# A change to a kernel

A Trainium2 kernel in raw Bass. Each change is traced through the code before it is run; then its result is given, and at the end why.

## The inputs

From the reference program:

~~~python
kernel_name = 'mk_gnn_preln_d1_gnn_r8_3d1fe4'
_drawn_inputs = setup_inputs
def setup_inputs(seed: int=0):
    np.random.seed(seed)
    _w = jnp.asarray
    def _rec_inputs():
        import jax
        import jax.numpy as jnp
        _gk = jax.random.key(seed)
        x = -0.0002117 + 1 * jax.random.normal(jax.random.fold_in(_gk, 1), (12500, 256), jnp.float32)
        src = jax.random.randint(jax.random.fold_in(_gk, 2), (200000,), 0, 12500, jnp.int32)
        dst = jax.random.randint(jax.random.fold_in(_gk, 3), (200000,), 0, 12500, jnp.int32)
        _o = jnp.argsort(dst, stable=True)
        src = src[_o]
        dst = dst[_o]
        return (x, src, dst)
    x, src, dst = _rec_inputs()
    def _L0_gnn_setup():
        import jax, jax.numpy as jnp
        import numpy as np
        N = 12500
        D = 256
        E = 37500
        BN_EPS = 1e-05
        def _batchnorm(x, gamma, beta):
            mean = jnp.mean(x, axis=0)
            var = jnp.var(x, axis=0)
            return (x - mean) * jax.lax.rsqrt(var + BN_EPS) * gamma + beta
        key = jax.random.key(seed)
        ks = jax.random.split(key, 8)
        h = jax.random.normal(ks[0], (N, D), dtype=jnp.float32)
        edge_index = jax.random.randint(ks[1], (2, E), 0, N, dtype=jnp.int64)
        W1 = jax.random.normal(ks[2], (D, 2 * D), dtype=jnp.float32) / np.sqrt(D)
        b1 = jnp.zeros((2 * D,), dtype=jnp.float32)
        g1 = jnp.ones((2 * D,), dtype=jnp.float32)
        bt1 = jnp.zeros((2 * D,), dtype=jnp.float32)
        W2 = jax.random.normal(ks[3], (2 * D, D), dtype=jnp.float32) / np.sqrt(2 * D)
        b2 = jnp.zeros((D,), dtype=jnp.float32)
        g2 = jnp.ones((D,), dtype=jnp.float32)
        bt2 = jnp.zeros((D,), dtype=jnp.float32)
        eps_gin = jnp.zeros((), dtype=jnp.float32)
        return {'h': h, 'edge_index': edge_index, 'W1': W1, 'b1': b1, 'g1': g1, 'bt1': bt1, 'W2': W2, 'b2': b2, 'g2': g2, 'bt2': bt2, 'eps_gin': eps_gin}
    _L0_gnn_all = _L0_gnn_setup()
    _L0_gnn_in = {k: v for k, v in _L0_gnn_all.items() if k in ('W1', 'b1', 'g1', 'bt1', 'W2', 'b2', 'g2', 'bt2', 'eps_gin')}
    del _L0_gnn_all
    return {'x': x, 'src': src, 'dst': dst, 'L0_gnn_W1': _L0_gnn_in['W1'], 'L0_gnn_b1': _L0_gnn_in['b1'], 'L0_gnn_g1': _L0_gnn_in['g1'], 'L0_gnn_bt1': _L0_gnn_in['bt1'], 'L0_gnn_W2': _L0_gnn_in['W2'], 'L0_gnn_b2': _L0_gnn_in['b2'], 'L0_gnn_g2': _L0_gnn_in['g2'], 'L0_gnn_bt2': _L0_gnn_in['bt2'], 'L0_gnn_eps_gin': _L0_gnn_in['eps_gin']}
def setup_inputs(seed=0):
    import zlib
    import numpy as np
    out = dict(_drawn_inputs(seed))
    spreads = {'L0_gnn_b1': (0.0, 0.8),
     'L0_gnn_g1': (1.0, 0.2),
     'L0_gnn_bt1': (0.0, 0.302),
     'L0_gnn_b2': (0.0, 0.8),
     'L0_gnn_g2': (1.0, 0.2),
     'L0_gnn_bt2': (0.0, 0.1)}
    factors = {}
    for name, (base, spread) in spreads.items():
        noise = np.random.default_rng([zlib.crc32(name.encode()), seed]).standard_normal(out[name].shape)
        drawn = base * np.exp(spread * noise) if base else spread * noise
        out[name] = jnp.asarray(drawn.astype(out[name].dtype))
    for name, factor in factors.items():
        out[name] = (out[name] * factor).astype(out[name].dtype)
    return out
~~~

## The kernel

This version passes the check below. Parts that the changes do not touch are left out, as marked.

~~~python
import concourse.bass as bass
from concourse import mybir
from contextlib import ExitStack
P = 128
D = 256
F = 512
DB, FB = D // P, F // P
GT = 4
GI = 4
SLOTS = GT * GI
W = 96
LN_EPS = BN_EPS = 1e-5
# ... lines 13 to 19 stand in the diff
    f32, i32 = mybir.dt.float32, mybir.dt.int32
    ALU = mybir.AluOpType
    ACT = mybir.ActivationFunctionType
    X = mybir.AxisListType.X
    N, E = x.shape[0], src.shape[0]
    NI = ceil(E, P * SLOTS)
    NT = ceil(N, P)
# ... lines 27 to 32 stand in the diff
    REDGE = E % P
    NZ = NT * P + W
    GW = max(w for w in range(1, BANK + 1) if N % w == 0)
    NW = N // GW
    LAG = 2
    NQF, NQ = N // QN, ceil(N, QN)
    TAILN = N - NQF * QN
    ctx = ExitStack()
    with ctx:
        def sb(name, shape, dt=f32):
            return ctx.enter_context(nc.sbuf_tensor(name, shape, dt))
        def sem(name):
            return ctx.enter_context(nc.semaphore(name))
        t_dram = nc.dram_tensor("t_and_h_T", (NT, P, (FB + DB) * P), f32, kind="Internal").ap()
        aggT = sb("aggT", [P, DB, NZ])
        ring = sb("ring", [P, (SLOTS + 2 * GT) * D])
        rows = ring[:, 0:SLOTS * D].rearrange("p (s d) -> p s d", d=D)
        hrow = ring[:, SLOTS * D:].rearrange("p (b s d) -> p b s d", b=2, d=D)
        tin = ring[:, 0:2 * Q * FB * P].rearrange("p (b c f n) -> p b c f n", b=2, c=Q, n=P)
        rl = ring[:, 0:2 * DB * QN].rearrange("p (b f n) -> p b f n", b=2, n=QN)
        work = sb("work", [P, 8192])
# ... lines 54 to 60 stand in the diff
        g_dst = work[:, 1600:1601]
        g_stat, g_mv, g_nb = work[:, 1610:1616], work[:, 1620:1622], work[:, 1624:1625]
        g_idx = work[:, 1632:1633].bitcast(i32)
        HW = Q * DB * P
        tables = sb("tables", [P, max(2 * EB * P + NE, 2 * HW)])
        src_i = tables[:, 0:EB * P].bitcast(i32)
        dst_f = tables[:, EB * P:2 * EB * P]
# ... lines 68 to 82 stand in the diff
        b2T, g2T, bt2T = prmT[:, 12:14], prmT[:, 14:16], prmT[:, 16:18]
        eps1 = sb("eps1", [P, 1])
        chk = sb("chk", [P, 4])
        flag_f = sb("flag_f", [1, 1])
        flag = sb("flag", [1, 1], i32)
# ... lines 88 to 105 stand in the diff
        tmp1 = sb("tmp1", [P, FB])
        mv2 = sb("mv2", [P, DB, 2])
        sc2 = sb("sc2", [P, DB])
        sh2 = sb("sh2", [P, DB])
        tmp2 = sb("tmp2", [P, DB])
# ... lines 111 to 117 stand in the diff
        c_ps = [[ps[:, 2 * b + f, :] for f in range(DB)] for b in (0, 1)]
# ... lines 119 to 124 stand in the diff
        s_base, s_pre, s_flagT, s_flag = sem("s_base"), sem("s_pre"), sem("s_flagT"), sem("s_flag")
        s_gd, s_gi, s_gr, s_gs, s_gh, s_gm, s_gp, s_gv, s_gq, s_gend = (
            sem(n) for n in ("s_gd", "s_gi", "s_gr", "s_gs", "s_gh", "s_gm", "s_gp", "s_gv", "s_gq", "s_gend"))
        s_idx = sem("s_idx")
# ... lines 129 to 137 stand in the diff
        s_u, s_c, s_y, s_yst = sem("s_u"), sem("s_c"), sem("s_y"), sem("s_yst")
        s_x = [sem(f"s_x{b}") for b in range(XR)]
# ... lines 140 to 149 stand in the diff
            if n > first:
                with eng.Fori(first, n) as i:
                    body(i)
        def chunks(eng, un, n_full, body, tail):
            rounds = n_full // un
            def round_(r):
                for k in range(un):
                    body(r * un + k, k, r)
            if rounds:
                over(eng, 1, rounds, round_)
            for q in range(rounds * un, n_full):
                body(q, q % un, q // un)
            if TAILN:
                tail(n_full, n_full % un, n_full // un)
# ... lines 164 to 175 stand in the diff
                                 ).then_inc(s_tab[n], 16)
                if REDGE:
                    at += RROWS * P
# ... lines 179 to 181 left out
            for a in (b1, g1, bt1, b2, g2, bt2):
                k = a.shape[0] // P
                sp.dma_start(prm[r:r + k, :], a.rearrange("(r c) -> r c", c=P)).then_inc(s_prm, 16)
                r += k
            sp.dma_start(eps1[:, :], eps_gin.partition_broadcast(P)).then_inc(s_prm, 16)
# ... lines 187 to 230 stand in the diff
            full = NQF // XR
            if full > 1:
                with sp.Fori(1, full) as r:
# ... lines 234 to 239 left out
        def _(pool):
            nc.gpsimd.memset(tab_i[0][:, EB - 1, :], 0).then_inc(s_pad, 1)
            nc.gpsimd.memset(tab_i[1][:, EB - 1, :], N).then_inc(s_pad, 1)
            nc.gpsimd.memset(ident[:, :], 0.0).then_inc(s_ident, 1)
# ... lines 244 to 262 stand in the diff
                            in_offset=bass.IndirectOffsetOnAxis(ap=idx[:, s:s + 1], axis=0)).then_inc(s_rows[j], 16)
            gather(0)
            pool.wait_ge(s_flag, 1)
            ok = pool.value_load(flag[0:1, 0:1], min_val=0, max_val=1)
# ... lines 267 to 282 stand in the diff
        @block.vector
        def _(dve):
            V = nc.vector
            def partial_moments(rows_of, stats, s_stats):
                for r, o in zip(rows_of, stats):
                    last = V.bn_stats(o, r)
                last.then_inc(s_stats, 1)
            def moments(stats, mean_var, s_stats, s_mean, v):
                wait_apart(dve, s_stats, v)
                for o, m in zip(stats, mean_var):
                    last = V.bn_aggr(m, o)
                last.then_inc(s_mean, 1)
# ... lines 295 to 299 left out
            done = [0]
            def own(instruction):
# ... lines 302 to 332 stand in the diff
            own(V.tensor_copy(prmT[:, :], misc_ps[:, BANK - 18:BANK]))
            own(V.tensor_scalar(eps1[:, :], eps1[:, :], 1.0, None, ALU.add))
            dve.wait_ge(s_flagT, 2)
            own(V.tensor_reduce(flag_f[:, :], ps[0:1, 7, 0:P], X, ALU.min))
# ... lines 337 to 347 stand in the diff
                    V.tensor_copy(g_dst, dst_f[:, bass.ds(t, 1)]).then_inc(s_gd, 1)
                    dve.wait_ge(s_gr, 16 * t + 16)
                    V.bn_stats(g_stat, g_row).then_inc(s_gd, 1)
                    wait_apart(dve, s_gd, own + 2)
                    V.bn_aggr(g_mv, g_stat).then_inc(s_gv, 1)
                    dve.wait_ge(s_gq, t + 1)
                    V.reciprocal(g_mv[:, 1:2], g_mv[:, 1:2]).then_inc(s_gd, 1)
                    dve.wait_ge(s_gd, own + 3)
                    V.scalar_tensor_tensor(g_nb, g_mv[:, 0:1], -1.0, g_mv[:, 1:2], ALU.mult, ALU.mult).then_inc(s_gs, 1)
                    dve.wait_ge(s_gh, t + 1)
                    V.memset(g_nb, 0.0).then_inc(s_gd, 1)
                    with dve.Fori(0, NW) as w:
                        n = t * NW + w
                        dve.wait_ge(s_gd, own + 4 + 2 * w)
                        V.tensor_tensor(g_sel, g_iota, g_dst.to_broadcast([P, GW]), ALU.is_equal).then_inc(s_gm, 1)
                        dve.wait_ge(s_gm, n + 1)
                        V.tensor_scalar(g_dst, g_dst, float(-GW), None, ALU.add).then_inc(s_gd, 1)
# ... lines 365 to 381 stand in the diff
                r = j % 2
                scale_and_shift(mv[:, r, :, 0], mv[:, r, :, 1], nb[:, r, :], s_sd, s_rstd, s_st, i * GI + j + 1)
            def selection(i, j):
                g = i * GI + j
                V.tensor_tensor(sel[:, j % 2, :, :],
                                rel[:, bass.ds(g * GT, GT)].unsqueeze(2).to_broadcast([P, GT, W]),
                                iota_w[:, :].unsqueeze(1).to_broadcast([P, GT, W]), ALU.is_equal).then_inc(s_sel, 1)
            def next_rows(i, j):
# ... lines 390 to 398 stand in the diff
            def statistics_node_tile(c, n=P):
                dve.wait_ge(s_xt, 16 * c + 16)
                partial_moments([xt[0:n, :]], [xst[0:n, :]], s_xbn)
            def mean_and_var_node_tile(c, n=P):
# ... lines 403 to 453 stand in the diff
                    last = V.bn_aggr(mean_var[:, f, :], stats_[:, f, :])
                last.then_inc(s_own, 1)
# ... lines 456 to 458 left out
                V.tensor_tensor(scale[:, :], tmp[:, :], gT, ALU.mult).then_inc(s_own, 1)
                dve.wait_ge(s_own, 3)
                V.tensor_tensor(tmp[:, :], mean_var[:, :, 0], scale[:, :], ALU.mult).then_inc(s_own, 1)
                dve.wait_ge(s_own, 4)
                V.tensor_tensor(shift[:, :], btT, tmp[:, :], ALU.subtract).then_inc(s_own, 1)
            batch_norm(st1, mv1, g1T, bt1T, sc1, sh1, tmp1, FB, s_bn1, s_root1, s_tst, NT)
            def y_chunk(q, k, r, n=QN):
                dve.wait_ge(s_hin[k], 16 * r + 16)
                dve.wait_ge(s_c, q + 1)
                tiles = ceil(n, P)
                for f in range(DB):
                    for a, b, t0, t1 in (((0, n, 0, tiles),) if n % P == 0 else
# ... lines 471 to 474 left out
                        last = V.scalar_tensor_tensor(
# ... lines 476 to 478 left out
                last.then_inc(s_y, 1)
                dve.wait_ge(s_y, q + 1)
                for f in range(DB):
                    last = V.bn_stats(st2[:, f, bass.ds(q * 6, 6)], aggT[:, f, bass.ds(q * QN, n)])
                last.then_inc(s_yst, 1)
            chunks(dve, 4, NQF, y_chunk, lambda q, k, r: y_chunk(q, k, r, TAILN))
            batch_norm(st2, mv2, g2T, bt2T, sc2, sh2, tmp2, DB, s_bn2, s_root2, s_yst, NQ)
# ... lines 486 to 504 stand in the diff
                    S.activation(g_h, g_row, ACT.Relu, bias=g_nb, scale=g_mv[:, 1:2]).then_inc(s_gh, 1)
                act.wait_ge(s_gend, 2)
            def root(i, j):
                act.wait_ge(s_mv, i * GI + j + 1)
                var = mv[:, j % 2, :, 1]
                S.activation(var, var, ACT.Sqrt, bias=LN_EPS).then_inc(s_sd, 1)
            def root_node_tile(c, n=P):
                act.wait_ge(s_xmv, c + 1)
                S.activation(xmv[0:n, 1:2], xmv[0:n, 1:2], ACT.Sqrt, bias=LN_EPS).then_inc(s_xsd, 1)
# ... lines 514 to 520 stand in the diff
                                        bias=nb[:, r, k:k + 1], scale=mv[:, r, k, 1:2])
# ... lines 522 to 562 stand in the diff
            batch_root(mv1, tmp1, s_bn1, s_root1)
# ... lines 564 to 570 stand in the diff
                                        tin[:, k % 2, 0:tiles, f, :], ACT.Relu, bias=sh1[:, f:f + 1],
                                        scale=sc1[:, f:f + 1])
                last.then_inc(s_u, 1)
            chunks(act, 4, NQF, relu1, lambda q, k, r: relu1(q, k, r, ceil(TAILN, P)))
# ... lines 575 to 581 stand in the diff
                                        bias=sh2[:, f:f + 1], scale=sc2[:, f:f + 1])
                last.then_inc(s_rl, 1)
            chunks(act, XR, NQF, relu2, lambda q, k, r: relu2(q, k, r, TAILN))
        @block.tensor
# ... lines 586 to 611 stand in the diff
                        for f in range(DB):
                            last = T.matmul(g_ps[:, f, 0:GW], g_h[:, f * P:(f + 1) * P], g_sel, start=True, stop=True)
                        last.then_inc(s_gp, 1)
                pe.wait_ge(s_gend, 2)
            def aggregate(i, j):
# ... lines 617 to 623 stand in the diff
                        last = T.matmul(agg_ps[r][:, f, :], hrow[:, r, k, f * P:(f + 1) * P], sel[:, r, k, :],
                                        start=k == 0, stop=k == GT - 1)
# ... lines 626 to 662 stand in the diff
                        last = T.matmul(c_ps[k % 2][m][:, 0:n], W2s[:, f, m * P:(m + 1) * P], u[:, k % 2, f, 0:n],
                                        start=f == 0, stop=f == FB - 1)
                last.then_inc(s_c, 1)
# ... lines 666 to 672 stand in the diff
                        at = (m % 2) * D + f * P
                        last = T.transpose(o_ps[k % 2][0:n // 4, m // 2, at:at + P], rl[:, k % 2, f, m:n:4],
                                           ident[:, :])
                last.then_inc(s_oT, 1)
# ... lines 677 to 695 left out
~~~

## The check

Each version is built for the chip and then run in the instruction-level simulator with its race detector on. The run must end, and the outputs must be finite and agree with the reference within bounds. A version can fail by a data race, a semaphore race, a deadlock, NaN or inf, wrong values, a read of memory that it has not written, or a refusal by the build. The simulator fills memory that was never written with NaN and refuses most reads of bytes that still belong to an earlier tile.

## Change 1, to the kernel above

~~~diff
--- before.py
+++ after.py
@@ -13,7 +13,7 @@
 BANK = 512
 Q = 4
 QN = Q * P
-XR = 4
+XR = 8
 def ceil(a, b):
     return -(-a // b)
 def build(nc, x, src, dst, W1, b1, g1, bt1, W2, b2, g2, bt2, eps_gin, out):
@@ -27,6 +27,8 @@
     assert NI == NT and NI >= 4 and N % 4 == 0 and NI * GI <= BANK
     LASTN = N - P * (NT - 1)
     NG, NE = NI * GI, NI * SLOTS
+    TILES = ceil(E, P)
+    GROUPS = ceil(TILES, GT)
     EB = ceil(NE, P)
     FULLB = E // (P * P)
     RROWS = E // P - FULLB * P
@@ -54,7 +56,15 @@
         tab_i = [work[:, n * EB * P:(n + 1) * EB * P].bitcast(i32).rearrange("p (b e) -> p b e", e=P) for n in (0, 1)]
         tab_f = [work[:, (2 + n) * EB * P:(3 + n) * EB * P].rearrange("p (b e) -> p b e", e=P) for n in (0, 1)]
         u = work[:, 0:4096].rearrange("p (b f n) -> p b f n", b=2, n=QN)
-        xo = work[:, 4096:8192].rearrange("p (b k d) -> p b k d", b=XR, d=D)
+        n_sts, n_w1, n_sel, n_tb, n_zt = FB * NT * 6, DB * F, 2 * GT * W, FB * P, DB * P
+        ONCE = [n_sts, n_w1, n_sel, n_tb, n_zt, D, D, DB * P]
+        X2 = 384
+        assert DB * NQ * 6 <= X2
+        once = sb("once", [P, max(sum(ONCE), X2 + (XR - 4) * Q * D)])
+        piece = [once[:, sum(ONCE[:n]):sum(ONCE[:n + 1])] for n in range(len(ONCE))]
+        xo = [a.rearrange("p (k d) -> p k d", d=D) for a in
+              [work[:, 4096 + b * Q * D:4096 + (b + 1) * Q * D] for b in range(4)]
+              + [once[:, X2 + b * Q * D:X2 + (b + 1) * Q * D] for b in range(XR - 4)]]
         g_row, g_h = work[:, 0:D], work[:, D:2 * D]
         g_sel = work[:, 2 * D:2 * D + GW]
         g_iota = work[:, 1024:1024 + GW]
@@ -68,15 +78,18 @@
         rel = tables[:, 2 * EB * P:2 * EB * P + NE]
         hin = [a.rearrange("p (c f n) -> p c f n", c=Q, n=P) for a in
                (ring[:, 4 * HW:5 * HW], ring[:, 5 * HW:6 * HW], tables[:, 0:HW], tables[:, HW:2 * HW])]
-        rel_g = rel[:, :].rearrange("p (g k) -> p g k", k=GT)
+        rel_g = rel.rearrange("p (g k) -> p g k", k=GT)
         idx = sb("idx", [P, SLOTS], i32)
-        base_f = sb("base_f", [P, NG])
         base_i = sb("base_i", [1, NG], i32)
-        sched = sb("sched", [P, NG], i32)
-        sel = sb("sel", [P, 2, GT, W])
+        sel = piece[2].rearrange("p (b k w) -> p b k w", b=2, w=W)
+        early_ = ring[:, SLOTS * D:]
+        first_i = early_[0:SLOTS, 0:P].bitcast(i32)
+        first_f = early_[0:SLOTS, P:2 * P]
+        row0 = early_[:, 2 * P:3 * P]
+        base_f = early_[:, 512:512 + NG]
+        sched = early_[:, 1024:1024 + NG].bitcast(i32)
         iota_w = sb("iota_w", [P, W])
         ident = sb("ident", [P, P])
-        row0 = sb("row0", [P, P])
         prm = sb("prm", [18, P])
         prmT = sb("prmT", [P, 18])
         b1T, g1T, bt1T = prmT[:, 0:4], prmT[:, 4:8], prmT[:, 8:12]
@@ -88,18 +101,18 @@
         st = sb("st", [P, 2, GT, 6])
         mv = sb("mv", [P, 2, GT, 2])
         nb = sb("nb", [P, 2, GT])
-        xt = sb("xt", [P, D])
+        xt = piece[5]
         xst = sb("xst", [P, 6])
         xmv = sb("xmv", [P, 2])
         xnb = sb("xnb", [P, 1])
-        hx = sb("hx", [P, D])
-        zt = sb("zt", [P, DB, P])
-        tb = sb("tb", [P, FB + DB, P])
-        W1s = sb("W1s", [P, DB, F])
+        hx = piece[6]
+        hTs = piece[7].rearrange("p (f n) -> p f n", n=P)
+        zt = [a.rearrange("p (f n) -> p f n", n=P) for a in (piece[4], work[:, 7168:7168 + n_zt])]
+        tb = [a.rearrange("p (f n) -> p f n", n=P) for a in (piece[3], work[:, 7424:7424 + n_tb])]
+        W1s = piece[1].rearrange("p (k n) -> p k n", n=F)
         W2s = sb("W2s", [P, FB, D])
-        sts = sb("sts", [P, max(FB * NT, DB * NQ) * 6])
-        st1 = sts[:, 0:FB * NT * 6].rearrange("p (f s) -> p f s", f=FB)
-        st2 = sts[:, 0:DB * NQ * 6].rearrange("p (f s) -> p f s", f=DB)
+        st1 = piece[0].rearrange("p (f s) -> p f s", f=FB)
+        st2 = once[:, 0:DB * NQ * 6].rearrange("p (f s) -> p f s", f=DB)
         mv1 = sb("mv1", [P, FB, 2])
         sc1 = sb("sc1", [P, FB])
         sh1 = sb("sh1", [P, FB])
@@ -111,7 +124,7 @@
         ps = ctx.enter_context(nc.psum_tensor("ps", [P, 8, BANK], f32))
         agg_ps = [ps[:, b, 0:DB * W].rearrange("p (f w) -> p f w", w=W) for b in (0, 1)]
         hT_ps = ps[:, 2, 0:D].rearrange("p (f n) -> p f n", n=P)
-        t_ps = ps[:, 3, :].rearrange("p (f n) -> p f n", n=P)
+        t_ps = [ps[:, b, :].rearrange("p (f n) -> p f n", n=P) for b in (3, 4)]
         tr_ps = [ps[:, 4 + b, :] for b in (0, 1)]
         misc_ps = ps[:, 6, :]
         g_ps = ps[:, 6:8, :]
@@ -119,6 +132,7 @@
         o_ps = [ps[:, 4 + 2 * b:6 + 2 * b, :] for b in (0, 1)]
         s_ident, s_iota, s_pad, s_zero, s_w = (sem(n) for n in ("s_ident", "s_iota", "s_pad", "s_zero", "s_w"))
         s_apart = sem("s_apart")
+        s_first, s_firstf, s_firstT = sem("s_first"), sem("s_firstf"), sem("s_firstT")
         s_tab = [sem("s_tab_src"), sem("s_tab_dst")]
         s_prm, s_par = sem("s_prm"), sem("s_par")
         s_tabf, s_tr, s_trc = sem("s_tabf"), sem("s_tr"), sem("s_trc")
@@ -129,9 +143,9 @@
         s_rows = [sem(f"s_rows{j}") for j in range(GI)]
         s_bn, s_mv, s_sd, s_rstd, s_st, s_h, s_sel, s_agg, s_add = (
             sem(n) for n in ("s_bn", "s_mv", "s_sd", "s_rstd", "s_st", "s_h", "s_sel", "s_agg", "s_add"))
-        s_xt, s_xbn, s_xmv, s_xsd, s_xrs, s_xst, s_hx, s_hT, s_hTc, s_zt, s_t, s_tb, s_tst, s_td = (
+        s_xt, s_xbn, s_xmv, s_xsd, s_xrs, s_xst, s_hx, s_hT, s_hTc, s_zt, s_t, s_tb, s_tst, s_td, s_hs = (
             sem(n) for n in ("s_xt", "s_xbn", "s_xmv", "s_xsd", "s_xrs", "s_xst", "s_hx", "s_hT", "s_hTc", "s_zt", "s_t",
-                             "s_tb", "s_tst", "s_td"))
+                             "s_tb", "s_tst", "s_td", "s_hs"))
         s_bn1, s_bn2, s_root1, s_root2 = sem("s_bn1"), sem("s_bn2"), sem("s_root1"), sem("s_root2")
         s_tin = [sem(f"s_tin{b}") for b in range(2)]
         s_hin = [sem(f"s_hin{b}") for b in range(4)]
@@ -140,10 +154,14 @@
         s_o = [sem(f"s_o{b}") for b in range(XR)]
         s_rl, s_oT, s_sum = sem("s_rl"), sem("s_oT"), sem("s_sum")
         NTR = 2 * ceil(EB, 4)
-        ZP = NZ // 4
+        ZP, ZV = NZ // 10, NZ // 6
         def wait_apart(eng, s, value):
             eng.wait_ge(s, value)
             eng.sem_inc(s_apart, 1)
+        def tiles_of(i, j):
+            return GT if not isinstance(i, int) or i < NI - 1 else max(0, min(GT, TILES - (i * GI + j) * GT))
+        def at_least(i, least):
+            return not isinstance(i, int) or i >= least
         def over(eng, first, n, body):
             for i in range(min(first, n)):
                 body(i)
@@ -164,12 +182,13 @@
         block = ctx.enter_context(nc.Block())
         @block.sync
         def _(sp):
-            for n, a in enumerate((src, dst)):
-                if FULLB:
+            sp.dma_start(first_i, src[0:SLOTS * P].rearrange("(t e) -> t e", e=P)).then_inc(s_first, 16)
+            if FULLB:
+                for n, a in ((1, dst), (0, src)):
                     sp.dma_start(tab_i[n][:, 0:FULLB, :], a[0:FULLB * P * P].rearrange("(b p e) -> p b e", p=P, e=P)
                                  ).then_inc(s_tab[n], 16)
             sp.wait_ge(s_pad, 2)
-            for n, a in enumerate((src, dst)):
+            for n, a in ((1, dst), (0, src)):
                 at = FULLB * P * P
                 if RROWS:
                     sp.dma_start(tab_i[n][0:RROWS, FULLB, :], a[at:at + RROWS * P].rearrange("(p e) -> p e", e=P)
@@ -187,44 +206,64 @@
             sp.dma_start(W1s[:, :, :], W1.rearrange("(k p) n -> p k n", p=P)).then_inc(s_w, 16)
             sp.dma_start(W2s[:, :, :], W2.rearrange("(k p) n -> p k n", p=P)).then_inc(s_w, 16)
             def load_node_tile(c, n=P):
-                if not isinstance(c, int) or c > 0:
+                if at_least(c, 1):
                     sp.wait_ge(s_hx, c)
                 sp.dma_start(xt[0:n, :], x[bass.ds(c * P, n), :]).then_inc(s_xt, 16)
-            def store_node_tile(c):
+            def store_hT(c):
+                sp.wait_ge(s_hTc, c + 1)
+                sp.dma_start(t_dram[bass.ds(c, 1), :, FB * P:].rearrange("c p f -> (c p) f"),
+                             hTs.rearrange("p f n -> p (f n)")).then_inc(s_hs, 16)
+            def store_tT(c, b=0):
                 sp.wait_ge(s_tb, c + 1)
-                sp.dma_start(t_dram[bass.ds(c, 1), :, :].rearrange("c p f -> (c p) f"),
-                             tb[:, :, :].rearrange("p f n -> p (f n)")).then_inc(s_td, 16)
-            def node_tile(c):
+                sp.dma_start(t_dram[bass.ds(c, 1), :, 0:FB * P].rearrange("c p f -> (c p) f"),
+                             tb[b].rearrange("p f n -> p (f n)")).then_inc(s_td, 16)
+            def node_tiles(c):
                 load_node_tile(c + 1)
-                store_node_tile(c)
+                store_hT(c)
+                if at_least(c, 1):
+                    store_tT(c - 1)
             load_node_tile(0)
-            over(sp, 1, NT - 2, node_tile)
+            over(sp, 1, NT - 2, node_tiles)
             load_node_tile(NT - 1, LASTN)
-            store_node_tile(NT - 2)
-            store_node_tile(NT - 1)
-            sp.wait_ge(s_td, 16 * NT)
-            sp.wait_ge(s_agg, NG)
-            sp.wait_ge(s_sel, NG)
+            store_hT(NT - 2)
+            store_tT(NT - 3)
             def load_t(q, k, r, tiles=Q):
-                if not isinstance(q, int) or q >= 2:
+                if at_least(q, 2):
                     sp.wait_ge(s_u, q - 1)
                 of = t_dram[bass.ds(q * Q, tiles), :, :].rearrange("c p f -> p c f")
                 sp.dma_start(tin[:, k % 2, 0:tiles, :, :].rearrange("p c f n -> p c (f n)"),
                              of[:, :, 0:FB * P]).then_inc(s_tin[k % 2], 16)
-                if not isinstance(q, int) or q >= 4:
+                if at_least(q, 4):
                     sp.wait_ge(s_y, q - 3)
                 sp.dma_start(hin[k][:, 0:tiles, :, :].rearrange("p c f n -> p c (f n)"),
                              of[:, :, FB * P:]).then_inc(s_hin[k], 16)
             def load_x(q, k, r, rows_=P):
-                if not isinstance(q, int) or q >= XR:
+                if at_least(q, XR):
                     sp.wait_ge(s_o[k], 16 * r)
-                sp.dma_start(xo[0:rows_, k, :, :].rearrange("p k d -> p (k d)"),
+                sp.dma_start(xo[k][0:rows_, :, :].rearrange("p k d -> p (k d)"),
                              x[bass.ds(q * QN, rows_ * 4), :].rearrange("(p k) d -> p (k d)", k=4)
                              ).then_inc(s_x[k], 16)
+            sp.wait_ge(s_agg, GROUPS)
+            sp.wait_ge(s_sel, GROUPS)
+            sp.wait_ge(s_td, 16 * (NT - 2))
+            sp.wait_ge(s_hs, 16 * (NT - 1))
+            ahead = min(2, NQF - 1)
+            for q in range(ahead):
+                load_t(q, q, 0)
+            store_hT(NT - 1)
+            store_tT(NT - 2)
+            store_tT(NT - 1, 1)
+            sp.wait_ge(s_td, 16 * NT)
+            sp.wait_ge(s_hs, 16 * NT)
+            sp.wait_ge(s_bn1, 5)
             early = min(XR, NQF)
-            for q in range(early):
-                load_x(q, q, 0)
-            chunks(sp, 4, NQF, load_t, lambda q, k, r: load_t(q, k, r, ceil(TAILN, P)))
+            def load_both(q, k, r):
+                if at_least(q, ahead):
+                    load_t(q, k, r)
+                if isinstance(q, int) and q < 4:
+                    for m in range(2 * q, min(2 * q + 2, early)):
+                        load_x(m, m, 0)
+            chunks(sp, 4, NQF, load_both, lambda q, k, r: load_t(q, k, r, ceil(TAILN, P)))
             def rest_x(r):
                 for k in range(XR):
                     load_x(r * XR + k, k, r)
@@ -244,19 +283,21 @@
             pool.wait_ge(s_ident, 1)
             nc.gpsimd.affine_select(out=ident[:, :], in_=ident[:, :], compare_op=ALU.not_equal, fill=1.0, base=0,
                                     pattern=[[-1, P]], channel_multiplier=1).then_inc(s_ident, 1)
-            nc.gpsimd.iota(sched[:, :], pattern=[[P, NI], [0, GI]], base=P * (1 - LAG),
+            nc.gpsimd.iota(sched, pattern=[[P, NI], [0, GI]], base=P * (1 - LAG),
                            channel_multiplier=0).then_inc(s_iota, 1)
             nc.gpsimd.iota(iota_w[:, :], pattern=[[1, W]], base=0, channel_multiplier=0,
                            allow_small_or_imprecise_dtypes=True).then_inc(s_iota, 1)
-            for f in range(DB):
-                nc.gpsimd.memset(aggT[:, f, 0:ZP], 0.0).then_inc(s_zero, 1)
+            nc.gpsimd.memset(aggT[:, :, 0:ZP], 0.0).then_inc(s_zero, 1)
             def gather(i):
                 for j in range(GI):
                     g = i * GI + j
-                    if not isinstance(i, int) or i > 0:
+                    tiles = tiles_of(i, j)
+                    if not tiles:
+                        continue
+                    if at_least(i, 1):
                         pool.wait_ge(s_h, g - GI + 1)
                     wait_apart(pool, s_idx, g + 1)
-                    for k in range(GT):
+                    for k in range(tiles):
                         s = j * GT + k
                         nc.gpsimd.indirect_dma_start(
                             out=rows[:, s, :], out_offset=None, in_=x[:, :],
@@ -267,16 +308,17 @@
             with pool.If(ok < 1):
                 nc.gpsimd.iota(g_iota, pattern=[[1, GW]], base=0, channel_multiplier=0,
                                allow_small_or_imprecise_dtypes=True).then_inc(s_iota, 1)
-                with pool.Fori(0, NE) as t:
+                with pool.Fori(0, TILES) as t:
                     wait_apart(pool, s_gi, t + 1)
                     nc.gpsimd.indirect_dma_start(
                         out=g_row, out_offset=None, in_=x[:, :],
                         in_offset=bass.IndirectOffsetOnAxis(ap=g_idx, axis=0)).then_inc(s_gr, 16)
-            over(pool, 0, NI - 1, lambda i: gather(i + 1))
+            over(pool, 0, NI - 2, lambda i: gather(i + 1))
+            gather(NI - 1)
             def store_out(q, k, r, rows_=P):
                 pool.wait_ge(s_sum, q + 1)
                 nc.gpsimd.dma_start(out[bass.ds(q * QN, rows_ * 4), :].rearrange("(p k) d -> p (k d)", k=4),
-                                    xo[0:rows_, k, :, :].rearrange("p k d -> p (k d)")).then_inc(s_o[k], 16)
+                                    xo[k][0:rows_, :, :].rearrange("p k d -> p (k d)")).then_inc(s_o[k], 16)
             chunks(pool, XR, NQF, store_out, lambda q, k, r: store_out(q, k, r, TAILN // 4))
             for k in range(XR):
                 pool.wait_ge(s_o[k], 16 * len(range(k, NQ, XR)))
@@ -302,31 +344,34 @@
                 done[0] += 1
                 instruction.then_inc(s_par, 1)
                 dve.wait_ge(s_par, done[0])
-            own(V.memset(row0[:, :], 0.0))
+            own(V.memset(row0, 0.0))
             own(V.memset(row0[0:1, :], 1.0))
+            V.memset(aggT[:, :, ZP:ZV], 0.0).then_inc(s_zero, 1)
+            dve.wait_ge(s_first, 16)
+            V.tensor_copy(first_f, first_i).then_inc(s_firstf, 1)
+            dve.wait_ge(s_firstT, 1)
+            V.tensor_copy(idx[:, :], misc_ps[:, 0:SLOTS]).then_inc(s_idx, GI)
             loads = 16 * (bool(FULLB) + bool(RROWS) + bool(REDGE))
-            for n in (0, 1):
+            for n in (1, 0):
                 dve.wait_ge(s_tab[n], loads)
                 V.tensor_copy(tab_f[n], tab_i[n]).then_inc(s_tabf, 1)
+            def tables_(n, first):
                 for b in range(NTR // 2):
                     w = min(4, EB - 4 * b) * P
-                    k = n * (NTR // 2) + b
-                    dve.wait_ge(s_tr, k + 1)
+                    dve.wait_ge(s_tr, first + b + 1)
                     to = (src_i, dst_f)[n]
-                    V.tensor_copy(to[:, 4 * b * P:4 * b * P + w], tr_ps[k % 2][:, 0:w]).then_inc(s_trc, 1)
-                if n == 0:
-                    dve.wait_ge(s_trc, NTR // 2)
-                    V.tensor_copy(idx[:, :], src_i[:, 0:SLOTS]).then_inc(s_idx, GI)
+                    V.tensor_copy(to[:, 4 * b * P:4 * b * P + w], tr_ps[b % 2][:, 0:w]).then_inc(s_trc, 1)
+            tables_(1, 0)
             dve.wait_ge(s_base, 1)
-            own(V.tensor_copy(base_f[:, :], misc_ps[:, 0:NG]))
+            own(V.tensor_copy(base_f, misc_ps[:, 0:NG]))
             own(V.tensor_copy(base_i[:, :], misc_ps[0:1, 0:NG]))
             dve.wait_ge(s_iota, 2)
             own(V.tensor_tensor(rel_g, dst_f[:, 0:NE].rearrange("p (g k) -> p g k", k=GT),
-                                base_f[:, :].unsqueeze(2).to_broadcast([P, NG, GT]), ALU.subtract))
-            own(V.tensor_tensor(base_f[:, :], base_f[:, :], sched[:, :], ALU.subtract))
-            own(V.tensor_reduce(chk[:, 3:4], rel[:, :], X, ALU.max))
-            own(V.tensor_reduce(chk[:, 1:2], rel[:, :], X, ALU.min))
-            own(V.tensor_reduce(chk[:, 2:3], base_f[:, :], X, ALU.min))
+                                base_f.unsqueeze(2).to_broadcast([P, NG, GT]), ALU.subtract))
+            own(V.tensor_tensor(base_f, base_f, sched, ALU.subtract))
+            own(V.tensor_reduce(chk[:, 3:4], rel, X, ALU.max))
+            own(V.tensor_reduce(chk[:, 1:2], rel, X, ALU.min))
+            own(V.tensor_reduce(chk[:, 2:3], base_f, X, ALU.min))
             own(V.tensor_scalar(chk[:, 0:1], chk[:, 3:4], -1.0, float(W - 1), ALU.mult, ALU.add))
             V.tensor_reduce(chk[:, 3:4], chk[:, 0:3], X, ALU.min).then_inc(s_pre, 1)
             dve.wait_ge(s_flagT, 1)
@@ -337,11 +382,13 @@
             V.tensor_scalar(flag[:, :], flag_f[:, :], 0.0, None, ALU.is_ge).then_inc(s_flag, 1)
             dve.wait_ge(s_flag, 1)
             ok = dve.value_load(flag[0:1, 0:1], min_val=0, max_val=1)
-            dve.wait_ge(s_zero, 2 * DB)
+            tables_(0, NTR // 2)
+            dve.wait_ge(s_trc, NTR)
+            dve.wait_ge(s_zero, 3)
             with dve.If(ok < 1):
                 dve.wait_ge(s_iota, 3)
                 V.memset(g_nb, 0.0).then_inc(s_gd, 1)
-                with dve.Fori(0, NE) as t:
+                with dve.Fori(0, TILES) as t:
                     own = t * (4 + 2 * NW) + 1
                     dve.wait_ge(s_gd, own)
                     V.tensor_copy(g_idx, src_i[:, bass.ds(t, 1)]).then_inc(s_gi, 1)
@@ -365,17 +412,17 @@
                         dve.wait_ge(s_gp, n + 1)
                         z = aggT[:, :, bass.ds(w * GW, GW)]
                         V.tensor_tensor(z, z, g_ps[:, :, 0:GW], ALU.add).then_inc(s_gd, 1)
-                V.memset(rel[:, :], -1.0).then_inc(s_gend, 1)
-                V.memset(base_i[:, :], 0).then_inc(s_gend, 1)
+                V.memset(rel, -1.0).then_inc(s_gend, 1)
+                V.memset(base_i[:, :], NT * P).then_inc(s_gend, 1)
                 dve.wait_ge(s_gend, 2)
-                dve.wait_ge(s_gd, NE * (4 + 2 * NW) + 1)
+                dve.wait_ge(s_gd, TILES * (4 + 2 * NW) + 1)
             def statistics(i, j):
-                dve.wait_ge(s_rows[j], 64 * i + 64)
+                dve.wait_ge(s_rows[j], 64 * i + 16 * tiles_of(i, j))
                 partial_moments([rows[:, j * GT + k, :] for k in range(GT)], [st[:, j % 2, k, :] for k in range(GT)],
                                 s_bn)
             def mean_and_var(i, j):
                 g, r = i * GI + j, j % 2
-                if not isinstance(g, int) or g >= 2:
+                if at_least(g, 2):
                     dve.wait_ge(s_h, g - 1)
                 moments([st[:, r, k, :] for k in range(GT)], [mv[:, r, k, :] for k in range(GT)], s_bn, s_mv, g + 1)
             def scale(i, j):
@@ -390,9 +437,9 @@
                 V.tensor_copy(idx[:, j * GT:(j + 1) * GT],
                               src_i[:, bass.ds((i + 1) * SLOTS + j * GT, GT)]).then_inc(s_idx, 1)
             def add_window(g, r):
-                at = dve.value_load(base_i[0:1, bass.ds(g, 1)], min_val=0, max_val=N)
+                at = dve.value_load(base_i[0:1, bass.ds(g, 1)], min_val=0, max_val=NT * P)
                 dve.wait_ge(s_agg, g + 1)
-                if not isinstance(g, int) or g > 0:
+                if at_least(g, 1):
                     dve.wait_ge(s_add, g)
                 z = aggT[:, :, bass.ds(at, W)]
                 V.tensor_tensor(z, z, agg_ps[r], ALU.add).then_inc(s_add, 1)
@@ -403,51 +450,54 @@
                 moments([xst[0:n, :]], [xmv[0:n, :]], s_xbn, s_xmv, c + 1)
             def scale_node_tile(c, n=P):
                 scale_and_shift(xmv[0:n, 0:1], xmv[0:n, 1:2], xnb[0:n, :], s_xsd, s_xrs, s_xst, c + 1)
-            def z_tile(c, added, n=P):
+            def z_tile(c, added, n=P, b=0):
                 dve.wait_ge(s_hTc, c + 1)
                 dve.wait_ge(s_add, added)
-                if not isinstance(c, int) or c > 0:
+                if at_least(c, 1) and b == 0:
                     dve.wait_ge(s_t, c)
-                V.scalar_tensor_tensor(zt[:, :, 0:n], tb[:, FB:FB + DB, 0:n], eps1[:, 0:1], aggT[:, :, bass.ds(c * P, n)],
+                V.scalar_tensor_tensor(zt[b][:, :, 0:n], hTs[:, :, 0:n], eps1[:, 0:1], aggT[:, :, bass.ds(c * P, n)],
                                        ALU.mult, ALU.add).then_inc(s_zt, 1)
-            def t_stats(c, n=P):
+            def t_stats(c, n=P, b=0):
                 dve.wait_ge(s_tb, c + 1)
                 for f in range(FB):
-                    last = V.bn_stats(st1[:, f, bass.ds(c * 6, 6)], tb[:, f, 0:n])
+                    last = V.bn_stats(st1[:, f, bass.ds(c * 6, 6)], tb[b][:, f, 0:n])
                 last.then_inc(s_tst, 1)
             def iteration(i):
-                c = i - LAG
-                tiles, tiles_before = not isinstance(i, int) or i >= LAG, not isinstance(i, int) or i > LAG
+                a, c = i - LAG + 1, i - LAG
                 for j in range(GI):
+                    if not tiles_of(i, j):
+                        continue
                     statistics(i, j)
-                    if tiles and j == 0:
-                        statistics_node_tile(c)
-                    if not isinstance(i, int) or i * GI + j >= 2:
+                    if at_least(a, 0) and j == 0:
+                        statistics_node_tile(a)
+                    if at_least(i * GI + j, 2):
                         add_window(i * GI + j - 2, j % 2)
                     mean_and_var(i, j)
-                    if tiles and j == 0:
-                        mean_and_var_node_tile(c)
+                    if at_least(a, 0) and j == 0:
+                        mean_and_var_node_tile(a)
                     selection(i, j)
-                    if not (isinstance(i, int) and i == NI - 1):
+                    if not isinstance(i, int) or i < NI - 1:
                         next_rows(i, j)
-                    if tiles_before and j == 1:
+                    if at_least(c, 1) and j == 1:
                         t_stats(c - 1)
                     scale(i, j)
-                    if tiles and j == 0:
-                        scale_node_tile(c)
-                    if tiles and j == 2:
+                    if at_least(a, 0) and j == 0:
+                        scale_node_tile(a)
+                    if at_least(c, 0) and j == 1:
                         z_tile(c, i * GI)
             over(dve, LAG + 1, NI - 1, iteration)
             iteration(NI - 1)
-            add_window(NG - 2, 0)
-            add_window(NG - 1, 1)
+            statistics_node_tile(NT - 1, LASTN)
+            mean_and_var_node_tile(NT - 1, LASTN)
+            add_window(GROUPS - 2, GROUPS % 2)
             t_stats(NT - 3)
-            for c, n in ((NT - 2, P), (NT - 1, LASTN)):
-                statistics_node_tile(c, n)
-                mean_and_var_node_tile(c, n)
-                scale_node_tile(c, n)
-                z_tile(c, NG, n)
-                t_stats(c, n)
+            scale_node_tile(NT - 1, LASTN)
+            add_window(GROUPS - 1, (GROUPS - 1) % 2)
+            z_tile(NT - 2, GROUPS)
+            V.memset(tb[1], 0.0)
+            z_tile(NT - 1, GROUPS, LASTN, 1)
+            t_stats(NT - 2)
+            t_stats(NT - 1, LASTN, 1)
             def batch_norm(stats_, mean_var, gT, btT, scale, shift, tmp, blocks, s_own, s_root, s_stats, v):
                 dve.wait_ge(s_stats, v)
                 for f in range(blocks):
@@ -486,19 +536,19 @@
             def residual(q, k, r, rows_=P):
                 dve.wait_ge(s_x[k], 16 * r + 16)
                 dve.wait_ge(s_oT, q + 1)
-                V.tensor_tensor(xo[0:rows_, k, :, :].rearrange("p k d -> p (k d)"),
+                V.tensor_tensor(xo[k][0:rows_, :, :].rearrange("p k d -> p (k d)"),
                                 o_ps[k % 2][0:rows_, :, :].rearrange("p b n -> p (b n)"),
-                                xo[0:rows_, k, :, :].rearrange("p k d -> p (k d)"), ALU.add).then_inc(s_sum, 1)
+                                xo[k][0:rows_, :, :].rearrange("p k d -> p (k d)"), ALU.add).then_inc(s_sum, 1)
             chunks(dve, XR, NQF, residual, lambda q, k, r: residual(q, k, r, TAILN // 4))
         @block.scalar
         def _(act):
             S = nc.scalar
-            for f in range(DB):
-                S.memzero(aggT[:, f, ZP:NZ]).then_inc(s_zero, 1)
+            act.preload_act_table(ACT.Sqrt)
+            S.memzero(aggT[:, :, ZV:NZ]).then_inc(s_zero, 1)
             act.wait_ge(s_flag, 1)
             ok = act.value_load(flag[0:1, 0:1], min_val=0, max_val=1)
             with act.If(ok < 1):
-                with act.Fori(0, NE) as t:
+                with act.Fori(0, TILES) as t:
                     act.wait_ge(s_gv, t + 1)
                     S.activation(g_mv[:, 1:2], g_mv[:, 1:2], ACT.Sqrt, bias=LN_EPS).then_inc(s_gq, 1)
                     act.wait_ge(s_gs, t + 1)
@@ -514,7 +564,7 @@
             def normalise(i, j):
                 g, r = i * GI + j, j % 2
                 act.wait_ge(s_st, g + 1)
-                if not isinstance(g, int) or g >= 2:
+                if at_least(g, 2):
                     act.wait_ge(s_agg, g - 1)
                 for k in range(GT):
                     last = S.activation(hrow[:, r, k, :], rows[:, j * GT + k, :], ACT.Relu,
@@ -522,41 +572,46 @@
                 last.then_inc(s_h, 1)
             def norm_node_tile(c, n=P):
                 act.wait_ge(s_xst, c + 1)
-                if not isinstance(c, int) or c > 0:
+                if at_least(c, 1):
                     act.wait_ge(s_hT, c)
                 S.activation(hx[0:n, :], xt[0:n, :], ACT.Relu, bias=xnb[0:n, :], scale=xmv[0:n, 1:2]).then_inc(s_hx, 1)
             def copy_hT(c, n=P):
                 act.wait_ge(s_hT, c + 1)
-                if not isinstance(c, int) or c > 0:
+                if at_least(c, 1):
+                    act.wait_ge(s_hs, 16 * c)
+                    act.wait_ge(s_zt, c)
+                S.copy(hTs[:, :, 0:n], hT_ps[:, :, 0:n]).then_inc(s_hTc, 1)
+            def t_and_b1(c, n=P, b=0):
+                act.wait_ge(s_t, c + 1)
+                if at_least(c, 1) and b == 0:
                     act.wait_ge(s_td, 16 * c)
-                S.copy(tb[:, FB:FB + DB, 0:n], hT_ps[:, :, 0:n]).then_inc(s_hTc, 1)
-            def t_and_b1(c, n=P):
-                act.wait_ge(s_t, c + 1)
-                if not isinstance(c, int) or c > 0:
                     act.wait_ge(s_tst, c)
                 for f in range(FB):
-                    last = S.activation(tb[:, f, 0:n], t_ps[:, f, 0:n], ACT.Identity, bias=b1T[:, f:f + 1], scale=1.0)
+                    last = S.activation(tb[b][:, f, 0:n], t_ps[b][:, f, 0:n], ACT.Identity, bias=b1T[:, f:f + 1],
+                                        scale=1.0)
                 last.then_inc(s_tb, 1)
             def iteration(i):
-                c = i - LAG
-                tiles = not isinstance(i, int) or i >= LAG
+                a, c = i - LAG + 1, i - LAG
                 for j in range(GI):
+                    if not tiles_of(i, j):
+                        continue
                     root(i, j)
-                    if tiles and j == 0:
-                        root_node_tile(c)
+                    if at_least(a, 0) and j == 0:
+                        root_node_tile(a)
                     normalise(i, j)
-                    if tiles and j == 0:
-                        norm_node_tile(c)
-                    if tiles and j == 1:
-                        copy_hT(c)
-                    if tiles and j == 3:
+                    if at_least(a, 0) and j == 0:
+                        norm_node_tile(a)
+                    if at_least(a, 0) and j == 2:
+                        copy_hT(a)
+                    if at_least(c, 0) and j == 2:
                         t_and_b1(c)
-            over(act, LAG, NI, iteration)
-            for c, n in ((NT - 2, P), (NT - 1, LASTN)):
-                root_node_tile(c, n)
-                norm_node_tile(c, n)
-                copy_hT(c, n)
-                t_and_b1(c, n)
+            over(act, LAG, NI - 1, iteration)
+            iteration(NI - 1)
+            root_node_tile(NT - 1, LASTN)
+            norm_node_tile(NT - 1, LASTN)
+            copy_hT(NT - 1, LASTN)
+            t_and_b1(NT - 2)
+            t_and_b1(NT - 1, LASTN, 1)
             def batch_root(mean_var, tmp, s_own, s_root):
                 act.wait_ge(s_own, 1)
                 S.activation(tmp[:, :], mean_var[:, :, 1], ACT.Sqrt, bias=BN_EPS).then_inc(s_root, 1)
@@ -564,7 +619,7 @@
             act.wait_ge(s_bn1, 5)
             def relu1(q, k, r, tiles=Q):
                 act.wait_ge(s_tin[k % 2], 32 * r + 16 * (k // 2) + 16)
-                if not isinstance(q, int) or q >= 2:
+                if at_least(q, 2):
                     act.wait_ge(s_c, q - 1)
                 for f in range(FB):
                     last = S.activation(u[:, k % 2, f, 0:tiles * P].rearrange("p (c n) -> p c n", n=P),
@@ -575,7 +630,7 @@
             batch_root(mv2, tmp2, s_bn2, s_root2)
             act.wait_ge(s_bn2, 5)
             def relu2(q, k, r, n=QN):
-                if not isinstance(q, int) or q >= 2:
+                if at_least(q, 2):
                     act.wait_ge(s_oT, q - 1)
                 for f in range(DB):
                     last = S.activation(rl[:, k % 2, f, 0:n], aggT[:, f, bass.ds(q * QN, n)], ACT.Relu,
@@ -586,26 +641,30 @@
         def _(pe):
             T = nc.tensor
             pe.wait_ge(s_ident, 2)
-            for n in (0, 1):
-                pe.wait_ge(s_tabf, n + 1)
+            pe.wait_ge(s_firstf, 1)
+            T.transpose(misc_ps[:, 0:SLOTS], first_f, ident[0:SLOTS, 0:SLOTS]).then_inc(s_firstT, 1)
+            def table(n, first):
+                pe.wait_ge(s_tabf, 2 - n)
                 for b in range(NTR // 2):
-                    k = n * (NTR // 2) + b
+                    k = first + b
                     if k >= 2:
                         pe.wait_ge(s_trc, k - 1)
                     for m in range(min(4, EB - 4 * b)):
-                        last = T.transpose(tr_ps[k % 2][:, m * P:(m + 1) * P], tab_f[n][:, 4 * b + m, :], ident[:, :])
+                        last = T.transpose(tr_ps[b % 2][:, m * P:(m + 1) * P], tab_f[n][:, 4 * b + m, :], ident[:, :])
                     last.then_inc(s_tr, 1)
-            pe.wait_ge(s_trc, NTR)
+            table(1, 0)
+            pe.wait_ge(s_trc, NTR // 2)
             pe.wait_ge(s_par, 2)
-            T.matmul(misc_ps[:, 0:NG], row0[:, :], dst_f[:, 0:NE:GT], start=True, stop=True).then_inc(s_base, 1)
+            T.matmul(misc_ps[:, 0:NG], row0, dst_f[:, 0:NE:GT], start=True, stop=True).then_inc(s_base, 1)
             pe.wait_ge(s_prm, 16 * 7)
             pe.wait_ge(s_pre, 1)
             T.transpose(misc_ps[:, BANK - 18:BANK], prm[:, :], ident[0:18, 0:18]).then_inc(s_flagT, 1)
             T.transpose(ps[0:1, 7, 0:P], chk[:, 3:4], ident[:, :]).then_inc(s_flagT, 1)
+            table(0, NTR // 2)
             pe.wait_ge(s_flag, 1)
             ok = pe.value_load(flag[0:1, 0:1], min_val=0, max_val=1)
             with pe.If(ok < 1):
-                with pe.Fori(0, NE) as t:
+                with pe.Fori(0, TILES) as t:
                     wait_apart(pe, s_gh, t + 1)
                     with pe.Fori(0, NW) as w:
                         pe.wait_ge(s_gm, t * NW + w + 1)
@@ -617,7 +676,7 @@
                 g, r = i * GI + j, j % 2
                 pe.wait_ge(s_h, g + 1)
                 pe.wait_ge(s_sel, g + 1)
-                if not isinstance(g, int) or g >= 2:
+                if at_least(g, 2):
                     pe.wait_ge(s_add, g - 1)
                 for f in range(DB):
                     for k in range(GT):
@@ -626,37 +685,39 @@
                 last.then_inc(s_agg, 1)
             def transpose_h(c, n=P):
                 pe.wait_ge(s_hx, c + 1)
-                if not isinstance(c, int) or c > 0:
+                if at_least(c, 1):
                     pe.wait_ge(s_hTc, c)
                 for f in range(DB):
                     last = T.transpose(hT_ps[:, f, 0:n], hx[0:n, f * P:(f + 1) * P], ident[0:n, 0:n])
                 last.then_inc(s_hT, 1)
-            def times_W1(c, n=P):
+            def times_W1(c, n=P, b=0):
                 pe.wait_ge(s_zt, c + 1)
-                if not isinstance(c, int) or c > 0:
+                if at_least(c, 1) and b == 0:
                     pe.wait_ge(s_tb, c)
                 for m in range(FB):
                     for k in range(DB):
-                        last = T.matmul(t_ps[:, m, 0:n], W1s[:, k, m * P:(m + 1) * P], zt[:, k, 0:n],
+                        last = T.matmul(t_ps[b][:, m, 0:n], W1s[:, k, m * P:(m + 1) * P], zt[b][:, k, 0:n],
                                         start=k == 0, stop=k == DB - 1)
                 last.then_inc(s_t, 1)
             def iteration(i):
-                c = i - LAG
-                tiles = not isinstance(i, int) or i >= LAG
+                a, c = i - LAG + 1, i - LAG
                 for j in range(GI):
+                    if not tiles_of(i, j):
+                        continue
                     aggregate(i, j)
-                    if tiles and j == 0:
-                        transpose_h(c)
-                    if tiles and j == 2:
+                    if at_least(a, 0) and j == 0:
+                        transpose_h(a)
+                    if at_least(c, 0) and j == 1:
                         times_W1(c)
             pe.wait_ge(s_w, 32)
-            over(pe, LAG, NI, iteration)
-            for c, n in ((NT - 2, P), (NT - 1, LASTN)):
-                transpose_h(c, n)
-                times_W1(c, n)
+            over(pe, LAG, NI - 1, iteration)
+            iteration(NI - 1)
+            transpose_h(NT - 1, LASTN)
+            times_W1(NT - 2)
+            times_W1(NT - 1, LASTN, 1)
             def times_W2(q, k, r, n=QN):
                 pe.wait_ge(s_u, q + 1)
-                if not isinstance(q, int) or q >= 2:
+                if at_least(q, 2):
                     pe.wait_ge(s_y, q - 1)
                 for m in range(DB):
                     for f in range(FB):
@@ -666,7 +727,7 @@
             chunks(pe, 4, NQF, times_W2, lambda q, k, r: times_W2(q, k, r, TAILN))
             def transpose_out(q, k, r, n=QN):
                 pe.wait_ge(s_rl, q + 1)
-                if not isinstance(q, int) or q >= 2:
+                if at_least(q, 2):
                     pe.wait_ge(s_sum, q - 1)
                 for m in range(4):
                     for f in range(DB):
~~~

### Trace

1. Hunks in order:
- XR 4→8. New TILES, GROUPS.
- `once` holds eight pieces (st1, W1s, sel, tb[0], zt[0], xt, hx, hTs), and later st2 and xo[4..7].
- first_i/first_f/row0/base_f/sched sit in hrow's half of `ring`.
- tb[1], zt[1] sit in `work`. t_ps gets banks 3 and 4.
- New s_first, s_firstf, s_firstT, s_hs. ZP/ZV split aggT's clear three ways.
- sync: dst table first, separate hT and tT stores, early load_t, load_both.
- gpsimd: last gather trimmed. vector, scalar, tensor: node tiles one iteration earlier, last tile on its own buffers.

2. Constants. E=200000, N=12500. TILES=ceil(200000/128)=1563 (1562·128=199936, REDGE=64). NI=ceil(200000/2048)=98=NT, NG=392, NE=1568, EB=13, GROUPS=391. LASTN=12500−97·128=84. NQF=24, NQ=25, TAILN=212. NZ=98·128+96=12640, ZP=1264, ZV=2106. FULLB=12, RROWS=1562−1536=26. NTR=2·4=8. tiles_of(97,j): 1563−(388+j)·4 is 11, 7, 3, −1, so 4, 4, 3, 0. The last iteration runs j=0..2, groups 388 to 390, 391 in all, equal to GROUPS.

3. Space, in fp32 words. n_sts=4·98·6=2352, W1 1024, sel 768, tb 512, zt 256, xt 256, hx 256, hTs 256; sum 5680. X2+4·4·256=4480, so `once` is 5680 words. aggT 25280, ring (16+8)·256=6144, work 8192, tables max(3328+1568, 2·1024)=4896, W2s 1024, small tensors near 700. The total is about 52000 words, 208000 bytes, against roughly 208 KiB = 212992. That is within 5 KiB, so it needs care. Sum: 25280+6144+8192+4896+5680+1024=51216. Small: idx 16, base_i 392, iota_w 96, ident 128, prm 128, prmT 18, eps1 1, chk 4, flags 2, st 48, mv 16, nb 8, xst 6, xmv 2, xnb 1, mv1 8, sc1/sh1/tmp1 12, mv2 4, sc2/sh2/tmp2 6: 896. Total 52112 words = 208448 bytes, leaving about 4,400 before padding. Before: row0 128, base_f 392, sched 392, sel 768, xt, hx 512, zt 256, tb 768, W1s 1024, sts 2352 were separate: 6592. The new `once` is 5680, so the new total is smaller than the passing one by 912 words. Space closes.

4. Early pieces in hrow (words 0..2047 of that half). first_i uses 0..127, first_f 128..255, row0 256..383, base_f 512..903, sched 1024..1415; disjoint. Does normalise write hrow before those reads end? normalise waits `s_st`, produced by vector after all table work in its own queue, and `own` waits each completion. PE's row0 matmul precedes s_base, which vector awaited. sched is read by an `own` op. first_f is read before s_firstT. Closed.

5. idx start: `first_i` is 16 partitions × 128 ids, transposed to misc_ps[:,0:16]; the ids stay below 2^24, exact in fp32. `idx` gets s_idx += 4 and gather(0) waits g+1 = 1..4. misc_ps is bank 6; the base matmul rewrites bank 6 after `s_trc` ≥4, which vector increments after the idx copy. The trc copies follow it in order, though completion of the earlier copy is implied only through queue order; the vector queue is strict FIFO and held behind s_tabf work. DVE pipeline: later copies wait on s_tr. Closed.

6. Table transposes: PE k=0..3 with b%2 equal to k%2 since NTR/2=4. Table 0 uses k=4..7, waits s_trc ≥ k−1 = 3..6, and s_tabf ≥ 2. Vector's tables_(0,4) waits s_tr 5..8. tr_ps banks 4 and 5. PE issues table(0) after the flagT transposes; vector reaches tables_(0) after flag. No cycle: s_flag does not need table 0. The Block-wide `s_pad` and n order agree: tab_f order 1 then 0, PE waits 2−n = 1, 2. s_tab loads 16·3=48 each. The work region for tab_i/tab_f is 0..4·13·128=6656; tb[1] at 7424..7935, zt[1] at 7168..7423. Clear.

7. s_zero: pool 1, vector 1, scalar 1, wait 3. Regions 0..1264, 1264..2106, 2106..12640. Three increments from distinct engines meet only at the full count. Closed.

8. Gather(97): `over(pool,0,96,…)` gathers 1..96, then 97 for j=0..2. idx for it: next_rows at i=96 for all four j. The s_idx wait for g=390 is 391; vector supplies 4+97·4=392. s_rows for j=2: 64·97+48; pool posts 97·4+3 DMAs. In the 3-tile group slot 11 holds iteration 96's rows, statistically finite; rel there comes from pad dst N=12500. But pad dst: selection compares rel=N−base with iota; its window rows would add into columns ≥ N. Columns 12500.. lie in the pad past LASTN. The edge tile 1562 has 64 pads gathering row 0, likewise. Is hazard with slot 11 in `rows`, read by iteration 97 alone after its own iteration 96 use? Yes. Closed.

9. rel and chk still cover all 1568 columns, unchanged in meaning. base for group 391 is 12500, and max_val becomes 12544; window 12544+96=12640=NZ. Inside.

10. Node tile pipeline: a=i−1, c=i−2. Vector's iteration 1 starts a=0. over(dve,3,97) unrolls 0..2, loops 3..96. Scalar and PE unroll two: at i=2, a=1 and c=0; inside the Fori (i from 2) at_least is true for registers: c=0 gives `s_td ≥ 0`, `s_tst ≥ 0`, fine. Scalar at i=1, a=0 handled as int. Vector in the Fori has c≥1, t_stats(c−1) correct.

11. Order trip i, j=0: stats a, normalise, norm_node_tile(a) waits s_hT ≥ a. PE transpose_h(a) after aggregate(i,0), waits s_hx a+1 and s_hTc ≥ a. Scalar copies hT at j=2: waits s_hs ≥16a, s_zt ≥ a. z_tile(c) with c=a−1 is at vector j=1, giving s_zt=a. z_tile(c) waits s_hTc ≥ c+1 = a, from the previous iteration, and s_add ≥ 4i. Is that adds count met by j=1? add_window(4i+1−2=4i−1) at j=1 precedes it, so the add count is 4i. Columns c·128 complete with LAG 2: previously j=2 with the same `i*GI`. Good. PE times_W1(c) at j=1, scalar t_and_b1(c) at j=2, vector t_stats(c) at j=1 of the next iteration. scalar waits s_td ≥16c: store_tT(c−1) on sync.

12. Sync loop trip c: load(c+1) waits s_hx ≥ c+1; store_hT(c) waits s_hTc c+1; store_tT(c−1) waits s_tb ≥ c. load(c+1) overwrites xt after hx(c). At iteration i (a), scalar t_and_b1(c=a−1) waits store_tT(a−2), issued in trip a−1 after store_hT(a−1), done an iteration earlier. store_tT(a−1) comes after hT(a). No cycle. `over(sp,1,96)` covers c=0..95, then load(97), store_hT(96), store_tT(95). store_tT(95) needs tb 96: c=95 at i=97. hT(96) at i=97, j=2. Both present since j=2 exists in the last trip.

13. Tail. Scalar: root, norm, copy_hT(97) waits s_zt ≥97, which is z_tile(96), c+1=97. Vector: z_tile(96) waits s_hTc 97 and add 391. copy_hT(97) then overwrites hTs after it and after s_hs 16·97. But sync issues store_hT(96) before its waits; good. Before z_tile(96), `scale_node_tile(97)` waits s_xsd from root_node_tile(97). PE: transpose_h(97), times_W1(96), times_W1(97,b=1) writes bank 4. z_tile(96) waits s_t ≥ 96, met.

14. Does bank 4 of t_ps[1] meet other users? tr_ps is finished; c_ps uses ps[:, 2b+f], banks 0–3; o_ps bank 4..7 is later. times_W2(1) writes banks 2,3 after s_u, after bn1. Fine. c_ps bank 0 and 1 versus agg_ps reads: closed through s_bn1.

15. Shared counters: s_tb incremented 97 and 98 by scalar in order. s_td: sync waits 16·96 before early loads, with only 96 stores issued by then, exact. s_hs 16·97 likewise exact. s_tst by vector. Concurrent DMAs on s_td: store_tT(96) and (97) are in flight together, but no wait sits between 16·97 and 16·98 except the final one, on 16·98; scalar's t_and_b1(97,1) skips s_td. In the loop scalar's wait 16c precedes the next store. For s_hs, store_hT(97) follows 16·97. Fine.

16. Early load_t(0), load_t(1): tin covers ring words 0..2·4·4·128=4096, that is all of `rows`; hin[0], hin[1] take 4096..6143, hrow. Waits: s_agg 391 means hrow reads are done, and h done so rows reads by scalar done; vector bn_stats of rows precede too. The t_dram tiles 0..7 are stored. hin[2..3] on `tables` are loaded at q=2 and q=3, after s_bn1 5; selections done through s_sel 391. rl over ring words 0..2048 overlaps tin, after bn2, as before.

17. V.memset(tb[1],0.0) has no semaphore; scalar's t_and_b1(97,1) then writes tb[1][:, f, 0:84]. Are they ordered? Scalar waits s_t ≥ 98, from PE after s_zt ≥ 98, incremented by vector's z_tile(97), which is issued after the memset on the same queue. z_tile's completion is a later DVE instruction than the memset; the Trainium skill says DVE is strict FIFO and each next op waits for the pipe to drain, yet warns this does not make data visible without a semaphore, though one intervening operation removes the stale read. Here the semaphore is on the later instruction of the same engine, so the memset is before it in completion. The passing code does the same with `last.then_inc` on multi-op groups, so later completion covers earlier ones.

18. The tb[1], zt[1] region, words 7168..7935 of work, against xo[3] at 7168..8191: load_x(3) is issued in load_both(1), after s_bn1 5, and s_td 16·98. t_stats(97) reads precede bn1. `u` is 0..4095. xo[4..7] in `once` from 384 to 4480 overlaps st1 (0..2352) and W1s, sel, tb[0]: st1 is read by bn_aggr before s_bn1. st2 0..300 (2·25·6), written after bn1 on vector. hTs beyond 5424. Closed.

19. load_both for q 0..3: load_x 0..7. chunks(sp,4,24): rounds 6, over first=1 leaves q ints 0..3, so all eight issue. rest_x: full=24//8=3, Fori(1,3), q 8..23, then a tail whose lines are partly unprinted; XR appears generically. Deadlock? load_t(q) waits s_y q−3, s_u; load_x beyond 8 waits s_o after all load_t. s_o[k]≥16r: r=1 needs store(k). Tail q=24, k=24%8=0, r=3: waits s_o[0] 48. Parity k%2 for o_ps holds as 8 is even.

20. Stale hTs columns 84..127 in the last tile: copy_hT(97) writes 0:84; store_hT sends the whole, old finite tile. tb[1] zeroed. relu1 over full tiles reads finite data. sel rearranged, W1s written first by DMA. Uninitialised reads: none seen.

21. `act.preload_act_table(ACT.Sqrt)` and memzero 3-D on aggT: legal operand forms. Fallback: base_i set to 12544, window 12544..12640, rel −1 selects nothing; the table_ order precedes dve.If. With TILES trips, s_gr counts match. g_iota at 1024..1024+GW in work overlaps tab_i, whose reads: pool's iota under If waits only s_flag while vector's table-0 tab_f conversion completed before flag; but PE reads tab_f[0] at words 3328 and up, above. Closed; g_h, g_row are below too.

22. Weighing: the riskiest new access is the reuse of `once` and `work` tails by xo, closed by `sp.wait_ge(s_bn1, 5)`, and the unsignalled memset of tb[1], closed by s_zt 98 through s_t. No failing line is established; the forecast is a pass.

Verdict before the run: it passes the check (chance of passing: 77 in 100).

### Result

The version passed the check.

## Why change 1 passed

A near version deadlocked:

~~~text
DeadlockException: Deadlock detected!
simulate(): machine quiescent with 17 timeline(s) still parked — deadlock:
  Core 0: DVE waits for PE, PE waits for DVE.
  The program has branches, so an instruction said to be still to come may never run.
  Core 0: DVE is stuck at I-698 (TensorCopy, kernel.py:378): s_flagT (Sem118) is 0 and must be >= 1. PE I-2491 (Matmult, kernel.py:662) would add 1, but comes 6 instructions after I-2483, where PE is stuck; 1 more instruction would add to it.
[cut]
~~~

From that version to this one:

~~~diff
--- before.py
+++ after.py
@@ -414,5 +414,5 @@
                         V.tensor_tensor(z, z, g_ps[:, :, 0:GW], ALU.add).then_inc(s_gd, 1)
                 V.memset(rel, -1.0).then_inc(s_gend, 1)
-                V.memset(base_i[:, :], 0).then_inc(s_gend, 1)
+                V.memset(base_i[:, :], NT * P).then_inc(s_gend, 1)
                 dve.wait_ge(s_gend, 2)
                 dve.wait_ge(s_gd, TILES * (4 + 2 * NW) + 1)
@@ -438,5 +438,5 @@
                               src_i[:, bass.ds((i + 1) * SLOTS + j * GT, GT)]).then_inc(s_idx, 1)
             def add_window(g, r):
-                at = dve.value_load(base_i[0:1, bass.ds(g, 1)], min_val=0, max_val=N)
+                at = dve.value_load(base_i[0:1, bass.ds(g, 1)], min_val=0, max_val=NT * P)
                 dve.wait_ge(s_agg, g + 1)
                 if at_least(g, 1):
@@ -657,9 +657,9 @@
             pe.wait_ge(s_par, 2)
             T.matmul(misc_ps[:, 0:NG], row0, dst_f[:, 0:NE:GT], start=True, stop=True).then_inc(s_base, 1)
-            table(0, NTR // 2)
             pe.wait_ge(s_prm, 16 * 7)
             pe.wait_ge(s_pre, 1)
             T.transpose(misc_ps[:, BANK - 18:BANK], prm[:, :], ident[0:18, 0:18]).then_inc(s_flagT, 1)
             T.transpose(ps[0:1, 7, 0:P], chk[:, 3:4], ident[:, :]).then_inc(s_flagT, 1)
+            table(0, NTR // 2)
             pe.wait_ge(s_flag, 1)
             ok = pe.value_load(flag[0:1, 0:1], min_val=0, max_val=1)
~~~

The near version broke at the order of PE's work around the flag. `table(0, NTR // 2)` runs k = 4 to 7 and waits `pe.wait_ge(s_trc, k - 1)`, so 3, 4, 5, 6. Vector's `tables_(1, 0)` supplies only 4 increments of `s_trc`; the fifth comes from `tables_(0, NTR // 2)`, which vector reaches only after `dve.wait_ge(s_flagT, 1)` and `s_flag`.

In this version both `s_flagT` transposes precede `table(0, NTR // 2)` on PE. Their needs, `s_prm` and `s_pre`, do not wait for the src table's transposes; vector passes only that table's load and its copy into `tab_f[0]` on the way to `s_pre`. Vector gets its flag, starts copying, and PE's later waits are met.

The near version put `table(0, NTR // 2)` first; the other lines that differ change a memset's value and a load's bound, and touch no semaphore. PE passes k = 4 and 5, then stops at k = 6 for `s_trc` of 5. The message has vector stuck at I-698 with `s_flagT` 0, and PE I-2491, which would raise it, behind the stuck I-2483. That I-2483 is the k = 6 transpose is likely, not printed. The deciding rule is in the Trainium skill, page "Trainium Architecture — The Big Picture": each engine has its own instruction stream and the engines synchronize only through semaphores. Each stuck engine's missing increment lay behind the other's wait, so neither could be issued. The same cycle would hang a chip; the passing order removes it.

The trace in hindsight. The forecast was right. Step 6 decided it: it ran `s_trc` 3 to 6 and `s_tr` 5 to 8, and noted "PE issues table(0) after the flagT transposes". It closed the cycle by order, without counting that only 4 increments exist before the flag. Step 22 named other places as riskiest. No step that the verdict rests on proved false. Steps 1 and 4 call hrow's part of `ring` a half, but it is 2048 of 6144 words, a third; nothing follows from the slip. Step 19 rested partly on left-out lines for the tail of `rest_x`. The result settles the doubts about space, the `once` reuse and the unsignalled `V.memset(tb[1], 0.0)` for the build and simulator only. Nothing printed shows that the `ok < 1` branch was taken, so treat it as not run.

To carry over. When a table's transposes move relative to a flag handshake between two engines, count the increments the other engine can issue before it needs the flag, and compare that with every wait placed ahead of the flag's producer.
